# A change to a kernel

A Trainium2 kernel in Tile for eight cores. Each change is traced through the code before it is run; then its result is given, and at the end why.

## The inputs

From the reference program:

~~~python
kernel_name = 'mk_cond_seq_d2_seqx_r2_0f648b'
~~~

The reference program's inputs, by name, type and shape, before any split over the cores:

~~~text
x: bfloat16 [8, 512, 512]
fside_BxS_0: bfloat16 [8, 512]
cond_1024: bfloat16 [8, 512]
L0_cond_Wq: bfloat16 [512, 512]
L0_cond_bq: bfloat16 [512]
L0_cond_Wk: bfloat16 [512, 512]
L0_cond_bk: bfloat16 [512]
L0_cond_Wv: bfloat16 [512, 512]
L0_cond_bv: bfloat16 [512]
L0_cond_W1: bfloat16 [512, 2048]
L0_cond_b1: bfloat16 [2048]
L0_cond_W2: bfloat16 [2048, 512]
L0_cond_b2: bfloat16 [512]
L0_cond_Wc: bfloat16 [1024, 3072]
L0_cond_bc: bfloat16 [3072]
L0_cond_ln1_g: bfloat16 [512]
L0_cond_ln1_b: bfloat16 [512]
L0_cond_ln2_g: bfloat16 [512]
L0_cond_ln2_b: bfloat16 [512]
L1_cond_norm1_g: bfloat16 [512]
L1_cond_norm1_b: bfloat16 [512]
L1_cond_Wq: bfloat16 [512, 512]
L1_cond_Wk: bfloat16 [512, 512]
L1_cond_Wv: bfloat16 [512, 512]
L1_cond_Wo: bfloat16 [512, 512]
L1_cond_norm2_g: bfloat16 [512]
L1_cond_norm2_b: bfloat16 [512]
L1_cond_W1: bfloat16 [512, 2048]
L1_cond_W2: bfloat16 [2048, 512]
L1_cond_ada_W: bfloat16 [512, 3072]
L1_cond_ada_b: bfloat16 [3072]
~~~

## The kernel

This version passes the check below.

~~~python
import numpy as np
import ml_dtypes
from concourse import bass, mybir
AF = mybir.ActivationFunctionType
ALU = mybir.AluOpType
AX = mybir.AxisListType
BF = mybir.dt.bfloat16
F32 = mybir.dt.float32
I32 = mybir.dt.int32
ALL = ("core_a", "core_b", "hbm")
GROUPS = [list(range(8))]
EPS = 1e-5
def input_shard_spec():
    return {
        "x": (ALL, None, None),
        "L0_cond_Wc": (None, ALL),
        "L0_cond_bc": (ALL,),
        "L1_cond_ada_W": (None, ALL),
        "L1_cond_ada_b": (ALL,),
    }
def _constants():
    ident = np.eye(128, dtype=np.float32)
    rot = np.zeros((128, 128), np.float32)
    for h in range(4):
        for j in range(16):
            rot[32 * h + 2 * j + 1, 32 * h + j] = -1.0
            rot[32 * h + 2 * j, 32 * h + 16 + j] = 1.0
    inv = 1.0 / 10000.0 ** (np.arange(0, 32, 2, dtype=np.float32) / 32)
    fr = np.outer(np.arange(512, dtype=np.float32), inv)
    emb = np.concatenate([fr, fr], -1)
    cos = np.tile(np.cos(emb).T, (4, 1))
    sin = np.tile(np.sin(emb).T, (4, 1))
    sel = np.zeros((2, 128, 128), np.float32)
    one = np.zeros((2, 128, 32), np.float32)
    blk = np.zeros((128, 32), np.float32)
    for e in range(2):
        one[e, :, 16 * e:16 * e + 16] = 1.0
        for h in range(4):
            sel[e, 32 * h + 16 * e, 32 * h:32 * h + 32] = 1.0
    for h in range(4):
        blk[32 * h:32 * h + 32, 8 * h:8 * h + 8] = 1.0
    return np.concatenate([ident, rot, cos, sin, sel[0], sel[1], one[0], one[1], blk], 1).astype(ml_dtypes.bfloat16)
def kernel(tc, ins, outs):
    nc = tc.nc
    out = outs[0]
    V, S, G, T = nc.vector, nc.scalar, nc.gpsimd, nc.tensor
    from contextlib import ExitStack
    with ExitStack() as es:
        wp = es.enter_context(tc.sbuf_pool(name="wp", bufs=1))
        ap_ = es.enter_context(tc.sbuf_pool(name="ap", bufs=1))
        rp = es.enter_context(tc.sbuf_pool(name="rp", bufs=2))
        pp = es.enter_context(tc.psum_pool(name="pp", bufs=1))
        ps2 = es.enter_context(tc.psum_pool(name="ps2", bufs=2))
        mmn = [0]
        def mm_tile(dt=F32, shape=(128, 512), n=4):
            mmn[0] += 1
            return pp.tile(list(shape), dt, name=f"mm{mmn[0] % n}")
        cst = wp.tile([128, 1632], BF, name="cst")
        tcr = wp.tile([16, 512], BF, name="tcr")
        wc = wp.tile([128, 8, 384], BF, name="wc")
        ada = wp.tile([128, 4, 384], BF, name="ada")
        xin = wp.tile([128, 4, 512], BF, name="xin")
        b2row = wp.tile([1, 512], BF, name="b2row")
        cdr = nc.inline_tensor(_constants(), name="kconst")
        def wtile(name, kt, n, tag=None):
            return wp.tile([128, kt, n], BF, name=tag or "w_" + name)
        def wload(t, name, eng, step=None):
            kt = t.shape[1]
            src = ins[name][:, :].rearrange("(k p) n -> p k n", p=128)
            step = step or kt
            for a in range(0, kt, step):
                eng.dma_start(t[:, a:a + step, :], src[:, a:a + step, :])
            return t
        nc.sync.dma_start(tcr[0:8, :], ins["fside_BxS_0"][:, :])
        nc.scalar.dma_start(tcr[8:16, :], ins["cond_1024"][:, :])
        nc.sync.dma_start(cst[:, 0:128], cdr[:, 0:128])
        voff = {}
        def vload(names, nm, eng):
            rows = sum(ins[n].shape[0] // 128 for n in names)
            t = wp.tile([rows, 128], BF, name="vr" + nm)
            r = 0
            for n in names:
                k = ins[n].shape[0] // 128
                voff[n] = (nm, r)
                eng.dma_start(t[r:r + k, :], ins[n][:].rearrange("(k p) -> k p", p=128))
                r += k
            return t
        vra = vload(["L0_cond_bc", "L0_cond_ln1_g", "L0_cond_ln1_b", "L0_cond_bq", "L0_cond_bv"], "a", nc.gpsimd)
        wload(wc, "L0_cond_Wc", nc.scalar, 8)
        xv = ins["x"][0, :, :].rearrange("(t p) d -> p t d", p=128)
        nc.sync.dma_start(xin[:, 0:2, :], xv[:, 0:2, :])
        wq0 = wload(wtile("L0_cond_Wq", 4, 512), "L0_cond_Wq", nc.scalar)
        wk0 = wload(wtile("L0_cond_Wk", 4, 512), "L0_cond_Wk", nc.sync)
        nc.sync.dma_start(xin[:, 2:4, :], xv[:, 2:4, :])
        vrb = vload(["L1_cond_ada_b", "L0_cond_ln2_g", "L0_cond_ln2_b", "L1_cond_norm1_g", "L1_cond_norm1_b",
                     "L1_cond_norm2_g", "L1_cond_norm2_b", "L0_cond_b1"], "b", nc.gpsimd)
        wv0 = wload(wtile("L0_cond_Wv", 4, 512), "L0_cond_Wv", nc.sync)
        wload(ada, "L1_cond_ada_W", nc.sync)
        nc.sync.dma_start(b2row[:], ins["L0_cond_b2"][:].unsqueeze(0))
        w10 = wload(wtile("L0_cond_W1", 4, 2048), "L0_cond_W1", nc.sync, 2)
        nc.sync.dma_start(cst[:, 128:1632], cdr[:, 128:1632])
        w20 = wload(wtile("L0_cond_W2", 16, 512), "L0_cond_W2", nc.sync, 8)
        wq1 = wload(wtile("L1_cond_Wq", 4, 512, "w_L0_cond_Wq"), "L1_cond_Wq", nc.sync)
        wk1 = wload(wtile("L1_cond_Wk", 4, 512, "w_L0_cond_Wk"), "L1_cond_Wk", nc.sync)
        wv1 = wload(wtile("L1_cond_Wv", 4, 512, "w_L0_cond_Wv"), "L1_cond_Wv", nc.sync)
        wo1 = wload(wtile("L1_cond_Wo", 4, 512, "wc"), "L1_cond_Wo", nc.sync)
        w21 = wload(wtile("L1_cond_W2", 16, 512), "L1_cond_W2", nc.sync, 8)
        w11 = wload(wtile("L1_cond_W1", 4, 2048), "L1_cond_W1", nc.sync, 2)
        ident = cst[:, 0:128]
        rotm = cst[:, 128:256]
        cosT = cst[:, 256:768]
        sinT = cst[:, 768:1280]
        sel = [cst[:, 1280:1408], cst[:, 1408:1536]]
        onesel = [cst[:, 1536:1568], cst[:, 1568:1600]]
        blk = cst[:, 1600:1632]
        ones = ap_.tile([64, 128], BF, name="ones")
        G.memset(ones[:], 1.0)
        tcp = mm_tile(BF, (128, 4, 16))
        for i in range(4):
            T.transpose(tcp[:, i, :], tcr[:, 128 * i:128 * i + 128], ident[0:16, 0:16])
        tcT = ap_.tile([128, 4, 16], BF, name="tcT")
        V.tensor_copy(tcT[:], tcp[:])
        vcols = {}
        def vtrans(vr, nm):
            rows = vr.shape[0]
            vps = mm_tile(BF, (128, rows))
            T.transpose(vps[:], vr[:], ident[0:rows, 0:rows])
            vcols[nm] = ap_.tile([128, rows], F32, name="vcol" + nm)
            V.tensor_copy(vcols[nm][:], vps[:])
        def vc(name, k=4):
            nm, r = voff[name]
            return vcols[nm][:, r:r + k]
        def exchange(cps, bias, l):
            ccm = ap_.tile([128, 8, 3], F32, name=f"ccm{l}")
            V.tensor_tensor(ccm[:], cps[:].rearrange("p n b -> p b n"),
                            bias.unsqueeze(1).to_broadcast([128, 8, 3]), ALU.add)
            cca = ap_.tile([128, 8, 3], F32, name=f"cca{l}")
            with tc.collective(replica_groups=GROUPS, shared_outs=[cca[:]], sems=1) as cc:
                (recv,) = cc.sems
                inc = cc.remote_dma_broadcast_einops(cca[:], ccm[:], remote_sem=recv,
                                                     rearrange="R P S F -> S P R F")
                cc.wait_inc(recv, inc, acquire=[cca[:]])
            return cca
        vtrans(vra, "a")
        cps = mm_tile(F32, (128, 3, 8))
        for n in range(3):
            for k in range(8):
                T.matmul(cps[:, n, :], wc[:, k, 128 * n:128 * n + 128],
                         tcT[:, k % 4, (0 if k < 4 else 8):(8 if k < 4 else 16)],
                         start=k == 0, stop=k == 7)
        cnds = {0: exchange(cps, vc("L0_cond_bc", 3), 0)}
        def chunk(l, i):
            return cnds[l][:].rearrange("p s n -> p (s n)")[:, 4 * i:4 * i + 4]
        def affine(l, gi, bi, gname, bname, nm):
            ab = ap_.tile([128, 2, 4], F32, name="ab_" + nm)
            sc = ap_.tile([128, 4], F32, name="sc_" + nm)
            V.tensor_scalar(sc[:], chunk(l, gi), 1.0, None, ALU.add)
            V.scalar_tensor_tensor(ab[:, 0, :], sc[:], 0.0625, vc(gname), ALU.mult, ALU.mult)
            V.tensor_tensor(ab[:, 1, :], sc[:], vc(bname), ALU.mult)
            V.tensor_tensor(ab[:, 1, :], ab[:, 1, :], chunk(l, bi), ALU.add)
            return ab
        def ln_begin():
            return rp.tile([128, 2, 2, 6], F32, name="st", bufs=3)
        def ln_end(st, nch, xs):
            mv = rp.tile([128, 2, 2], F32, name="mv")
            for t in range(2):
                V.bn_aggr(mv[:, t, :], st[:, t, 0:nch, :].rearrange("p a b -> p (a b)"))
            vh = rp.tile([128, 2], F32, name="vh")
            y = rp.tile([128, 2], F32, name="y")
            t1 = rp.tile([128, 2], F32, name="t1")
            V.tensor_scalar(vh[:], mv[:, :, 1], EPS, None, ALU.add)
            V.tensor_scalar(y[:].bitcast(I32), vh[:].bitcast(I32), -0.5, float(0x5F3759DF), ALU.mult, ALU.add)
            for c in (3.0, 12.0):
                V.tensor_tensor(t1[:], y[:], y[:], ALU.mult)
                V.tensor_tensor(t1[:], t1[:], vh[:], ALU.mult)
                V.scalar_tensor_tensor(y[:], t1[:], c, y[:], ALU.subtract, ALU.mult)
            zs = []
            for t in range(2):
                z = rp.tile([128, 512], BF, name="z", bufs=4)
                V.tensor_scalar(z[:], xs[t], mv[:, t, 0:1], y[:, t:t + 1], ALU.subtract, ALU.mult)
                zs.append(z)
            return zs
        def to_feat(zs, ab, dst, hh, n=4):
            tp = mm_tile(BF, (128, 4, 256), n)
            for t in range(2):
                for i in range(4):
                    T.transpose(tp[:, i, 128 * t:128 * t + 128], zs[t][:, 128 * i:128 * i + 128], ident)
            for i in range(4):
                d = dst[:, i, 256 * hh:256 * hh + 256]
                if i % 2 == 0 or n < 4:
                    V.tensor_scalar(d, tp[:, i, :], ab[:, 0, i:i + 1], ab[:, 1, i:i + 1], ALU.mult, ALU.add)
                else:
                    S.activation(d, tp[:, i, :], AF.Identity, bias=ab[:, 1, i:i + 1], scale=ab[:, 0, i:i + 1])
        def bcast(col, nm):
            cb = rp.tile([128, 4], BF, name="cb")
            V.tensor_copy(cb[:], col)
            bp = mm_tile()
            for i in range(4):
                T.matmul(bp[:, 128 * i:128 * i + 128], cb[:, i:i + 1].to_broadcast([128, 128]), ident,
                         start=True, stop=True)
            t = ap_.tile([128, 512], BF, name=nm)
            S.copy(t[:], bp[:])
            return t
        zs0 = []
        for hh in range(2):
            st = ln_begin()
            for t in range(2):
                V.bn_stats(st[:, t, 0, :], xin[:, 2 * hh + t, :])
            zs0.append(ln_end(st, 1, [xin[:, 2 * hh + t, :] for t in range(2)]))
        def wtrans(w, nm):
            wt = ap_.tile([128, 4, 512], BF, name=nm)
            for j in range(4):
                tp = mm_tile(BF, (128, 4, 128))
                for i in range(4):
                    T.transpose(tp[:, i, :], w[:, i, 128 * j:128 * j + 128], ident)
                (V.tensor_copy if j % 2 == 0 else S.copy)(wt[:, j, :], tp[:].rearrange("p a b -> p (a b)"))
            return wt
        wqT = wtrans(wq0, "wqT")
        wkT = wtrans(wk0, "wkT")
        bqc = ap_.tile([128, 4], BF, name="bqc")
        V.tensor_copy(bqc[:], vc("L0_cond_bq"))
        mw = ap_.tile([128, 4, 512], BF, name="mw")
        for i in range(4):
            mp = mm_tile()
            for j in range(4):
                T.matmul(mp[:], wqT[:, j, 128 * i:128 * i + 128], wkT[:, j, :], start=j == 0, stop=j == 3)
            (V.tensor_copy if i % 2 == 0 else S.copy)(mw[:, i, :], mp[:])
        up = mm_tile(F32, (128, 4))
        for i in range(4):
            for j in range(4):
                T.matmul(up[:, i:i + 1], wkT[:, j, 128 * i:128 * i + 128], bqc[:, j:j + 1],
                         start=j == 0, stop=j == 3)
        uc = ap_.tile([128, 4], F32, name="uc")
        sc0 = 1.0 / float(np.sqrt(np.float32(512)))
        V.tensor_scalar(uc[:], up[:], sc0, None, ALU.mult)
        ab1 = affine(0, 1, 2, "L0_cond_ln1_g", "L0_cond_ln1_b", "l0a")
        hT = ap_.tile([128, 4, 512], BF, name="hT")
        for hh in range(2):
            to_feat(zs0[hh], ab1, hT, hh)
        gT = ap_.tile([128, 4, 512], BF, name="gT")
        for i in range(4):
            gp = mm_tile()
            for j in range(4):
                T.matmul(gp[:], mw[:, j, 128 * i:128 * i + 128], hT[:, j, :], start=j == 0, stop=j == 3)
            if i % 2 == 0:
                V.tensor_scalar(gT[:, i, :], gp[:], sc0, uc[:, i:i + 1], ALU.mult, ALU.add)
            else:
                S.activation(gT[:, i, :], gp[:], AF.Identity, bias=uc[:, i:i + 1], scale=sc0)
        a1b = bcast(chunk(0, 0), "a1b")
        abv = rp.tile([128, 4], F32, name="abv")
        V.tensor_tensor(abv[:], chunk(0, 0), vc("L0_cond_bv"), ALU.mult)
        abvb = bcast(abv[:], "abvb")
        xb = [ap_.tile([128, 512], F32, name=f"xb{t}") for t in range(4)]
        for t in range(4):
            G.tensor_tensor(xb[t][:], xin[:, t, :], abvb[:], ALU.add)
        rinv = ap_.tile([128, 4], F32, name="rinv")
        v0 = ap_.tile([128, 4, 512], BF, name="v0")
        prs = []
        def l0_scores(t):
            sp = mm_tile()
            for j in range(4):
                T.matmul(sp[:], gT[:, j, 128 * t:128 * t + 128], hT[:, j, :], start=j == 0, stop=j == 3)
            nm = rp.tile([128, 1], F32, name="nm")
            V.reduce_max(nm[:], sp[:], axis=AX.X, negate=True)
            pr = rp.tile([128, 512], BF, name="pr", bufs=4)
            rs = rp.tile([128, 1], F32, name="rs")
            S.activation(pr[:], sp[:], AF.Exp, bias=nm[:], accum_out=rs[:])
            V.reciprocal(rinv[:, t:t + 1], rs[:])
            prs.append(pr)
        def l0_v(t):
            vp = ps2.tile([128, 512], F32, name="s2")
            for j in range(4):
                T.matmul(vp[:], hT[:, j, 128 * t:128 * t + 128], wv0[:, j, :], start=j == 0, stop=j == 3)
            V.tensor_tensor(v0[:, t, :], vp[:], a1b[:], ALU.mult)
        pTs = []
        def l0_pt(t):
            tp = mm_tile(BF, (128, 4, 128))
            for k in range(4):
                T.transpose(tp[:, k, :], prs[t][:, 128 * k:128 * k + 128], ident)
            pT = ap_.tile([128, 4, 128], BF, name=f"pT{t}")
            S.copy(pT[:], tp[:])
            pTs.append(pT)
        l0_scores(0)
        l0_scores(1)
        for t in range(4):
            l0_v(t)
        l0_pt(0)
        l0_pt(1)
        l0_scores(2)
        l0_scores(3)
        gdum = ap_.tile([128, 1], F32, name="gdum")
        S.activation(gdum[:], prs[3][:, 0:1], AF.Gelu)
        ab2 = affine(0, 4, 5, "L0_cond_ln2_g", "L0_cond_ln2_b", "l0b") if False else None
        h2T = ap_.tile([128, 4, 512], BF, name="h2T")
        def l0_pv(hh):
            st = ln_begin()
            for t in (2 * hh, 2 * hh + 1):
                op = mm_tile()
                for k in range(4):
                    T.matmul(op[:], pTs[t][:, k, :], v0[:, k, :], start=k == 0, stop=k == 3)
                V.scalar_tensor_tensor(xb[t][:], op[:], rinv[:, t:t + 1], xb[t][:], ALU.mult, ALU.add)
                V.bn_stats(st[:, t % 2, 0, :], xb[t][:])
            return ln_end(st, 1, [xb[2 * hh + t][:] for t in range(2)])
        vtrans(vrb, "b")
        ab2 = affine(0, 4, 5, "L0_cond_ln2_g", "L0_cond_ln2_b", "l0b")
        zsa = l0_pv(0)
        l0_pt(2)
        l0_pt(3)
        to_feat(zsa, ab2, h2T, 0)
        zsb = l0_pv(1)
        a2b = bcast(chunk(0, 3), "a2b")
        to_feat(zsb, ab2, h2T, 1)
        th = ap_.tile([128, 4, 8], F32, name="th")
        S.activation(th[:], tcT[:, :, 8:16], AF.Tanh, scale=0.5)
        V.tensor_scalar(th[:], th[:], 0.5, 0.5, ALU.mult, ALU.add)
        sil = ap_.tile([128, 4, 8], BF, name="sil")
        V.tensor_tensor(sil[:], th[:], tcT[:, :, 8:16], ALU.mult)
        cps1 = mm_tile(F32, (128, 3, 8))
        for n in range(3):
            for k in range(4):
                T.matmul(cps1[:, n, :], ada[:, k, 128 * n:128 * n + 128], sil[:, k, :],
                         start=k == 0, stop=k == 3)
        cnds[1] = exchange(cps1, vc("L1_cond_ada_b", 3), 1)
        h1T = ap_.tile([128, 16, 512], BF, name="h1T")
        nb1, b1o = voff["L0_cond_b1"]
        def mlp1(w, src, hh, bias):
            for f4 in range(4):
                fp = ps2.tile([128, 4, 256], F32, name="s2")
                for q in range(4):
                    f = 4 * f4 + q
                    for j in range(4):
                        T.matmul(fp[:, q, :], w[:, j, 128 * f:128 * f + 128], src[:, j, 256 * hh:256 * hh + 256],
                                 start=j == 0, stop=j == 3)
                    if bias:
                        S.activation(h1T[:, f, 256 * hh:256 * hh + 256], fp[:, q, :], AF.Gelu,
                                     bias=vcols[nb1][:, b1o + f:b1o + f + 1])
                if not bias:
                    S.activation(h1T[:, 4 * f4:4 * f4 + 4, 256 * hh:256 * hh + 256], fp[:], AF.Gelu)
        mlp1(w10, h2T, 0, True)
        mlp1(w10, h2T, 1, True)
        ab3 = affine(1, 1, 0, "L1_cond_norm1_g", "L1_cond_norm1_b", "l1a")
        ab4 = affine(1, 4, 3, "L1_cond_norm2_g", "L1_cond_norm2_b", "l1b")
        gm1 = bcast(chunk(1, 2), "gm1")
        gm2 = bcast(chunk(1, 5), "gm2")
        xnT = ap_.tile([128, 4, 512], BF, name="wqT")
        edum = ap_.tile([128, 1], F32, name="edum")
        for hh in range(2):
            st = ln_begin()
            for t in (2 * hh, 2 * hh + 1):
                op = mm_tile()
                T.matmul(op[:], ones[0:1, :], b2row[:], start=True, stop=False)
                for f in range(16):
                    T.matmul(op[:], h1T[:, f, 128 * t:128 * t + 128], w20[:, f, :], start=False, stop=f == 15)
                gb = rp.tile([128, 512], BF, name="gb")
                for c in range(2):
                    cs = slice(256 * c, 256 * c + 256)
                    S.activation(gb[:, cs], op[:, cs], AF.Gelu)
                    V.tensor_tensor(gb[:, cs], gb[:, cs], a2b[:, cs], ALU.mult)
                    V.tensor_tensor(xb[t][:, cs], gb[:, cs], xb[t][:, cs], ALU.add)
                    V.bn_stats(st[:, t % 2, c, :], xb[t][:, cs])
            if hh == 1:
                S.activation(edum[:], gb[:, 511:512], AF.Exp, scale=0.0)
            zs = ln_end(st, 2, [xb[2 * hh + t][:] for t in range(2)])
            to_feat(zs, ab3, xnT, hh)
        for k in range(4):
            G.tensor_tensor(wo1[:, k, :], wo1[:, k, :], gm1[:], ALU.mult)
        for k in range(16):
            G.tensor_tensor(w21[:, k, :], w21[:, k, :], gm2[:], ALU.mult)
        v1 = ap_.tile([128, 4, 512], BF, name="wkT")
        attT = ap_.tile([128, 4, 512], BF, name="mw")
        qrT = ap_.tile([128, 4, 512], BF, name="hT")
        krT = ap_.tile([128, 4, 512], BF, name="gT")
        safe = ap_.tile([128, 4], F32, name="safe")
        sc1 = float(32 ** -0.5)
        LIM = 80.0 / sc1
        def proj(w, g, split):
            qp = mm_tile(n=2)
            step = 256 if split else 512
            for a in range(0, 512, step):
                for j in range(4):
                    T.matmul(qp[:, a:a + step], w[:, j, 128 * g:128 * g + 128], xnT[:, j, a:a + step],
                             start=j == 0, stop=j == 3)
            qb = rp.tile([128, 512], BF, name="qb", bufs=3)
            V.tensor_copy(qb[:], qp[:])
            return qb
        def rope(qb, dst, fast):
            rpp = mm_tile(n=2)
            T.matmul(rpp[:], rotm, qb[:], start=True, stop=True)
            ta = rp.tile([128, 512], BF, name="ta")
            tb = rp.tile([128, 512], BF, name="tb")
            E = V if fast else G
            E.tensor_tensor(ta[:], qb[:], cosT, ALU.mult)
            V.tensor_tensor(tb[:], rpp[:], sinT, ALU.mult)
            E.tensor_tensor(dst, ta[:], tb[:], ALU.add)
            sq = rp.tile([128, 512], BF, name="sq")
            if fast:
                S.activation(sq[:], dst, AF.Square)
            else:
                G.tensor_tensor(sq[:], dst, dst, ALU.mult)
            return sq
        def qk(g, split=False):
            qb = proj(wq1, g, split)
            kb = proj(wk1, g, split)
            if g == 0:
                for t in range(4):
                    vp = ps2.tile([128, 512], F32, name="s2")
                    for j in range(4):
                        T.matmul(vp[:], xnT[:, j, 128 * t:128 * t + 128], wv1[:, j, :], start=j == 0, stop=j == 3)
                    S.copy(v1[:, t, :], vp[:])
            sqs = [rope(qb, qrT[:, g, :], g == 0), rope(kb, krT[:, g, :], g == 0)]
            nq = mm_tile(n=2)
            for e in range(2):
                T.matmul(nq[32 * e:32 * e + 32, :], blk, sqs[e][:], start=True, stop=True, tile_position=(0, 32 * e))
            mx = rp.tile([64, 1], F32, name="mx")
            V.reduce_max(mx[:], nq[0:64, :], axis=AX.X)
            fl = rp.tile([64, 1], BF, name="fl")
            V.tensor_scalar(fl[:], mx[:], LIM, None, ALU.is_gt)
            T.matmul(nq[:, 0:1], ones[:], fl[:], start=True, stop=True)
            V.tensor_scalar(safe[:, g:g + 1], nq[:, 0:1], 0.5, sc1, ALU.is_lt, ALU.mult)
        class Half:
            pass
        def attn(H, hh, g):
            qs = slice(256 * hh, 256 * hh + 256)
            e = g % 2
            if g == 0:
                H.pv = pp.tile([128, 2, 256], F32, name="mm2")
                H.sm = pp.tile([128, 2, 256], F32, name="mm3")
                H.ps = {}
            for kp in range(2):
                pes = []
                for pr in range(2):
                    sp = ps2.tile([128, 2, 2, 256], F32, name="s2")
                    for kk in range(2):
                        k = 2 * kp + kk
                        for hl in range(2):
                            h = 2 * pr + hl
                            T.matmul(sp[:, hl, kk, :], krT[32 * h:32 * h + 32, g, 128 * k:128 * k + 128],
                                     qrT[32 * h:32 * h + 32, g, qs], start=True, stop=True)
                    pe = rp.tile([128, 2, 2, 256], BF, name="pe", bufs=6)
                    S.activation(pe[:], sp[:], AF.Exp, scale=safe[:, g:g + 1])
                    pes.append(pe)
                H.last = pes[1]
                for kk in range(2):
                    k = 2 * kp + kk
                    for h in range(4):
                        T.matmul(H.pv[32 * h:32 * h + 32, e, :], v1[:, k, 128 * g + 32 * h:128 * g + 32 * h + 32],
                                 pes[h // 2][:, h % 2, kk, :], start=k == 0, stop=k == 3, tile_position=(0, 32 * h))
                    for h in range(4):
                        T.matmul(H.sm[32 * h:32 * h + 32, g // 2, :], onesel[e], pes[h // 2][:, h % 2, kk, :],
                                 start=k == 0 and e == 0, stop=k == 3 and e == 1, tile_position=(0, 32 * h))
            pvs = rp.tile([128, 256], F32, name="pvs", bufs=4)
            V.tensor_copy(pvs[:], H.pv[:, e, :])
            H.ps[g] = pvs
            if e == 1:
                rib = rp.tile([128, 256], BF, name="rib")
                with nc.allow_low_precision(reason="softmax normaliser feeds a bf16 product"):
                    V.reciprocal(rib[:], H.sm[:, g // 2, :])
                for gg in (g - 1, g):
                    bc = mm_tile(n=2)
                    T.matmul(bc[:, 0:256], sel[gg % 2], rib[:], start=True, stop=True)
                    V.tensor_tensor(attT[:, gg, qs], H.ps[gg][:], bc[:, 0:256], ALU.mult)
        def wo_ln(hh, n):
            st = ln_begin()
            for t in (2 * hh, 2 * hh + 1):
                op = mm_tile(n=n)
                for g in range(4):
                    T.matmul(op[:], attT[:, g, 128 * t:128 * t + 128], wo1[:, g, :], start=g == 0, stop=g == 3)
                for c in range(2):
                    cs = slice(256 * c, 256 * c + 256)
                    V.tensor_tensor(xb[t][:, cs], op[:, cs], xb[t][:, cs], ALU.add)
                    V.bn_stats(st[:, t % 2, c, :], xb[t][:, cs])
            zs = ln_end(st, 2, [xb[2 * hh + t][:] for t in range(2)])
            to_feat(zs, ab4, h2T, hh, n)
        qk(0, True)
        H0, H1 = Half(), Half()
        for g in range(4):
            attn(H0, 0, g)
            if g < 3:
                qk(g + 1)
        for g in range(4):
            attn(H1, 1, g)
        one1 = ap_.tile([128, 1], F32, name="one1")
        S.activation(one1[:], H1.last[:, 1, 1, 255:256], AF.Identity, scale=0.0, bias=1.0)
        wo_ln(0, 2)
        pre = ap_.tile([128, 16, 256], BF, name="pre")
        for f2 in range(8):
            fp = mm_tile(F32, (128, 2, 256), 2)
            for q in range(2):
                f = 2 * f2 + q
                for j in range(4):
                    T.matmul(fp[:, q, :], w11[:, j, 128 * f:128 * f + 128], h2T[:, j, 0:256],
                             start=j == 0, stop=j == 3)
            V.tensor_copy(pre[:, 2 * f2:2 * f2 + 2, :], fp[:])
        for f4 in range(4):
            S.activation(h1T[:, 4 * f4:4 * f4 + 4, 0:256], pre[:, 4 * f4:4 * f4 + 4, :], AF.Gelu, scale=one1[:])
        wo_ln(1, 4)
        def mlp2(hh):
            evs = wp.tile([128, 2, 8, 512], BF, name=("w_L0_cond_W1", "w_L0_cond_W2")[hh])
            for t in (2 * hh, 2 * hh + 1):
                op = mm_tile()
                for f in range(16):
                    T.matmul(op[:], h1T[:, f, 128 * t:128 * t + 128], w21[:, f, :], start=f == 0, stop=f == 15)
                mine = ap_.tile([128, 512], BF, name=f"mine{t}")
                V.tensor_tensor(mine[:], op[:], xb[t][:], ALU.add)
                every = evs[:, t % 2, :, :]
                with tc.collective(replica_groups=GROUPS, shared_outs=[every], sems=1) as cc:
                    (recv,) = cc.sems
                    inc = cc.remote_dma_broadcast_einops(every, mine[:], remote_sem=recv,
                                                         repeat="R p f -> S p R f")
                    cc.wait_inc(recv, inc, acquire=[every])
                nc.sync.dma_start(out[:, 128 * t:128 * t + 128, :].rearrange("r p f -> p r f"), every)
        mlp2(0)
        mlp1(w11, h2T, 1, False)
        mlp2(1)
~~~

## The check

Each version is built for the chip and then run in the instruction-level simulator with its race detector on. The run must end, and the outputs must be finite and agree with the reference within bounds. A version can fail by a data race, a semaphore race, a deadlock, NaN or inf, wrong values, a read of memory that it has not written, or a refusal by the build. The simulator fills memory that was never written with NaN and refuses most reads of bytes that still belong to an earlier tile. Tile gives a tile its slot at its first write; tiles of one tag take their slots in the order in which the code first writes them, while other ready work may be reordered; a deadlock over slots is found when the kernel is built.

## Change 1, to the kernel above

~~~diff
--- before.py
+++ after.py
@@ -71,6 +71,11 @@
             for a in range(0, kt, step):
                 eng.dma_start(t[:, a:a + step, :], src[:, a:a + step, :])
             return t
+        wz = ap_.tile([128, 640], BF, name="wz")
+        V.memset(wz[:], 0.0)
+        wzp = mm_tile()
+        for i in range(14):
+            T.matmul(wzp[:], wz[:, 0:128], wz[:, 128:640], start=True, stop=True)
         nc.sync.dma_start(tcr[0:8, :], ins["fside_BxS_0"][:, :])
         nc.scalar.dma_start(tcr[8:16, :], ins["cond_1024"][:, :])
         nc.sync.dma_start(cst[:, 0:128], cdr[:, 0:128])
@@ -86,26 +91,30 @@
                 r += k
             return t
         vra = vload(["L0_cond_bc", "L0_cond_ln1_g", "L0_cond_ln1_b", "L0_cond_bq", "L0_cond_bv"], "a", nc.gpsimd)
-        wload(wc, "L0_cond_Wc", nc.scalar, 8)
         xv = ins["x"][0, :, :].rearrange("(t p) d -> p t d", p=128)
-        nc.sync.dma_start(xin[:, 0:2, :], xv[:, 0:2, :])
-        wq0 = wload(wtile("L0_cond_Wq", 4, 512), "L0_cond_Wq", nc.scalar)
-        wk0 = wload(wtile("L0_cond_Wk", 4, 512), "L0_cond_Wk", nc.sync)
+        wcv = ins["L0_cond_Wc"][:, :].rearrange("(k p) n -> p k n", p=128)
+        nc.scalar.dma_start(xin[:, 0:2, :], xv[:, 0:2, :])
+        wq0 = wload(wtile("L0_cond_Wq", 4, 512), "L0_cond_Wq", nc.sync, 2)
+        nc.scalar.dma_start(wc[:, 0:2, :], wcv[:, 0:2, :])
+        nc.scalar.dma_start(wc[:, 2:4, :], wcv[:, 2:4, :])
+        nc.sync.dma_start(wc[:, 4:6, :], wcv[:, 4:6, :])
+        nc.sync.dma_start(wc[:, 6:8, :], wcv[:, 6:8, :])
+        wk0 = wload(wtile("L0_cond_Wk", 4, 512), "L0_cond_Wk", nc.sync, 2)
         nc.sync.dma_start(xin[:, 2:4, :], xv[:, 2:4, :])
+        wv0 = wload(wtile("L0_cond_Wv", 4, 512), "L0_cond_Wv", nc.sync, 1)
+        wload(ada, "L1_cond_ada_W", nc.sync, 1)
         vrb = vload(["L1_cond_ada_b", "L0_cond_ln2_g", "L0_cond_ln2_b", "L1_cond_norm1_g", "L1_cond_norm1_b",
-                     "L1_cond_norm2_g", "L1_cond_norm2_b", "L0_cond_b1"], "b", nc.gpsimd)
-        wv0 = wload(wtile("L0_cond_Wv", 4, 512), "L0_cond_Wv", nc.sync)
-        wload(ada, "L1_cond_ada_W", nc.sync)
+                     "L1_cond_norm2_g", "L1_cond_norm2_b", "L0_cond_b1"], "b", nc.sync)
         nc.sync.dma_start(b2row[:], ins["L0_cond_b2"][:].unsqueeze(0))
-        w10 = wload(wtile("L0_cond_W1", 4, 2048), "L0_cond_W1", nc.sync, 2)
+        w10 = wload(wtile("L0_cond_W1", 4, 2048), "L0_cond_W1", nc.sync, 1)
         nc.sync.dma_start(cst[:, 128:1632], cdr[:, 128:1632])
-        w20 = wload(wtile("L0_cond_W2", 16, 512), "L0_cond_W2", nc.sync, 8)
+        w20 = wload(wtile("L0_cond_W2", 16, 512), "L0_cond_W2", nc.sync, 4)
         wq1 = wload(wtile("L1_cond_Wq", 4, 512, "w_L0_cond_Wq"), "L1_cond_Wq", nc.sync)
         wk1 = wload(wtile("L1_cond_Wk", 4, 512, "w_L0_cond_Wk"), "L1_cond_Wk", nc.sync)
         wv1 = wload(wtile("L1_cond_Wv", 4, 512, "w_L0_cond_Wv"), "L1_cond_Wv", nc.sync)
         wo1 = wload(wtile("L1_cond_Wo", 4, 512, "wc"), "L1_cond_Wo", nc.sync)
-        w21 = wload(wtile("L1_cond_W2", 16, 512), "L1_cond_W2", nc.sync, 8)
-        w11 = wload(wtile("L1_cond_W1", 4, 2048), "L1_cond_W1", nc.sync, 2)
+        w21 = wload(wtile("L1_cond_W2", 16, 512), "L1_cond_W2", nc.sync, 4)
+        w11 = wload(wtile("L1_cond_W1", 4, 2048), "L1_cond_W1", nc.sync, 1)
         ident = cst[:, 0:128]
         rotm = cst[:, 128:256]
         cosT = cst[:, 256:768]
@@ -181,16 +190,19 @@
                 zs.append(z)
             return zs
         def to_feat(zs, ab, dst, hh, n=4):
-            tp = mm_tile(BF, (128, 4, 256), n)
-            for t in range(2):
-                for i in range(4):
-                    T.transpose(tp[:, i, 128 * t:128 * t + 128], zs[t][:, 128 * i:128 * i + 128], ident)
-            for i in range(4):
-                d = dst[:, i, 256 * hh:256 * hh + 256]
-                if i % 2 == 0 or n < 4:
-                    V.tensor_scalar(d, tp[:, i, :], ab[:, 0, i:i + 1], ab[:, 1, i:i + 1], ALU.mult, ALU.add)
-                else:
-                    S.activation(d, tp[:, i, :], AF.Identity, bias=ab[:, 1, i:i + 1], scale=ab[:, 0, i:i + 1])
+            for u in range(2):
+                tp = mm_tile(BF, (128, 2, 256), n)
+                for t in range(2):
+                    for i in range(2):
+                        T.transpose(tp[:, i, 128 * t:128 * t + 128],
+                                    zs[t][:, 128 * (2 * u + i):128 * (2 * u + i) + 128], ident)
+                for i in range(2):
+                    f = 2 * u + i
+                    d = dst[:, f, 256 * hh:256 * hh + 256]
+                    if u == 0 or n < 4:
+                        V.tensor_scalar(d, tp[:, i, :], ab[:, 0, f:f + 1], ab[:, 1, f:f + 1], ALU.mult, ALU.add)
+                    else:
+                        S.activation(d, tp[:, i, :], AF.Identity, bias=ab[:, 1, f:f + 1], scale=ab[:, 0, f:f + 1])
         def bcast(col, nm):
             cb = rp.tile([128, 4], BF, name="cb")
             V.tensor_copy(cb[:], col)
@@ -280,17 +292,18 @@
             pT = ap_.tile([128, 4, 128], BF, name=f"pT{t}")
             S.copy(pT[:], tp[:])
             pTs.append(pT)
+        l0_v(0)
         l0_scores(0)
+        l0_v(1)
         l0_scores(1)
-        for t in range(4):
-            l0_v(t)
+        l0_v(2)
+        l0_scores(2)
+        l0_v(3)
+        l0_scores(3)
         l0_pt(0)
         l0_pt(1)
-        l0_scores(2)
-        l0_scores(3)
         gdum = ap_.tile([128, 1], F32, name="gdum")
         S.activation(gdum[:], prs[3][:, 0:1], AF.Gelu)
-        ab2 = affine(0, 4, 5, "L0_cond_ln2_g", "L0_cond_ln2_b", "l0b") if False else None
         h2T = ap_.tile([128, 4, 512], BF, name="h2T")
         def l0_pv(hh):
             st = ln_begin()
@@ -342,9 +355,21 @@
         ab4 = affine(1, 4, 3, "L1_cond_norm2_g", "L1_cond_norm2_b", "l1b")
         gm1 = bcast(chunk(1, 2), "gm1")
         gm2 = bcast(chunk(1, 5), "gm2")
+        for k in range(4):
+            G.tensor_tensor(wo1[:, k, :], wo1[:, k, :], gm1[:], ALU.mult)
+        for k in range(16):
+            G.tensor_tensor(w21[:, k, :], w21[:, k, :], gm2[:], ALU.mult)
         xnT = ap_.tile([128, 4, 512], BF, name="wqT")
         edum = ap_.tile([128, 1], F32, name="edum")
-        for hh in range(2):
+        v1 = ap_.tile([128, 4, 512], BF, name="wkT")
+        attT = ap_.tile([128, 4, 512], BF, name="mw")
+        qrT = ap_.tile([128, 4, 512], BF, name="hT")
+        krT = ap_.tile([128, 4, 512], BF, name="gT")
+        safe = ap_.tile([128, 5], F32, name="safe")
+        sc1 = float(32 ** -0.5)
+        LIM = 80.0 / sc1
+        A, B, ALLC = slice(0, 256), slice(256, 512), slice(0, 512)
+        def l0_mlp2(hh):
             st = ln_begin()
             for t in (2 * hh, 2 * hh + 1):
                 op = mm_tile()
@@ -360,130 +385,144 @@
                     V.bn_stats(st[:, t % 2, c, :], xb[t][:, cs])
             if hh == 1:
                 S.activation(edum[:], gb[:, 511:512], AF.Exp, scale=0.0)
-            zs = ln_end(st, 2, [xb[2 * hh + t][:] for t in range(2)])
-            to_feat(zs, ab3, xnT, hh)
-        for k in range(4):
-            G.tensor_tensor(wo1[:, k, :], wo1[:, k, :], gm1[:], ALU.mult)
-        for k in range(16):
-            G.tensor_tensor(w21[:, k, :], w21[:, k, :], gm2[:], ALU.mult)
-        v1 = ap_.tile([128, 4, 512], BF, name="wkT")
-        attT = ap_.tile([128, 4, 512], BF, name="mw")
-        qrT = ap_.tile([128, 4, 512], BF, name="hT")
-        krT = ap_.tile([128, 4, 512], BF, name="gT")
-        safe = ap_.tile([128, 4], F32, name="safe")
-        sc1 = float(32 ** -0.5)
-        LIM = 80.0 / sc1
-        def proj(w, g, split):
-            qp = mm_tile(n=2)
-            step = 256 if split else 512
-            for a in range(0, 512, step):
-                for j in range(4):
-                    T.matmul(qp[:, a:a + step], w[:, j, 128 * g:128 * g + 128], xnT[:, j, a:a + step],
-                             start=j == 0, stop=j == 3)
-            qb = rp.tile([128, 512], BF, name="qb", bufs=3)
-            V.tensor_copy(qb[:], qp[:])
+            return ln_end(st, 2, [xb[2 * hh + t][:] for t in range(2)])
+        def proj(w, g, cs, eng):
+            n = cs.stop - cs.start
+            qp = mm_tile(F32, (128, n), 2)
+            for j in range(4):
+                T.matmul(qp[:], w[:, j, 128 * g:128 * g + 128], xnT[:, j, cs], start=j == 0, stop=j == 3)
+            qb = rp.tile([128, n], BF, name="qb", bufs=4)
+            (S.copy if eng is S else V.tensor_copy)(qb[:], qp[:])
             return qb
-        def rope(qb, dst, fast):
-            rpp = mm_tile(n=2)
+        def rope(qb, dst, cs, fast):
+            n = cs.stop - cs.start
+            rpp = mm_tile(F32, (128, n), 2)
             T.matmul(rpp[:], rotm, qb[:], start=True, stop=True)
-            ta = rp.tile([128, 512], BF, name="ta")
-            tb = rp.tile([128, 512], BF, name="tb")
+            ta = rp.tile([128, n], BF, name="ta")
+            tb = rp.tile([128, n], BF, name="tb")
             E = V if fast else G
-            E.tensor_tensor(ta[:], qb[:], cosT, ALU.mult)
-            V.tensor_tensor(tb[:], rpp[:], sinT, ALU.mult)
-            E.tensor_tensor(dst, ta[:], tb[:], ALU.add)
-            sq = rp.tile([128, 512], BF, name="sq")
+            V.tensor_tensor(ta[:], qb[:], cosT[:, cs], ALU.mult)
+            V.tensor_tensor(tb[:], rpp[:], sinT[:, cs], ALU.mult)
+            E.tensor_tensor(dst[:, cs], ta[:], tb[:], ALU.add)
+            sq = rp.tile([128, n], BF, name="sq", bufs=3)
             if fast:
-                S.activation(sq[:], dst, AF.Square)
+                S.activation(sq[:], dst[:, cs], AF.Square)
             else:
-                G.tensor_tensor(sq[:], dst, dst, ALU.mult)
+                G.tensor_tensor(sq[:], dst[:, cs], dst[:, cs], ALU.mult)
             return sq
-        def qk(g, split=False):
-            qb = proj(wq1, g, split)
-            kb = proj(wk1, g, split)
-            if g == 0:
-                for t in range(4):
-                    vp = ps2.tile([128, 512], F32, name="s2")
-                    for j in range(4):
-                        T.matmul(vp[:], xnT[:, j, 128 * t:128 * t + 128], wv1[:, j, :], start=j == 0, stop=j == 3)
-                    S.copy(v1[:, t, :], vp[:])
-            sqs = [rope(qb, qrT[:, g, :], g == 0), rope(kb, krT[:, g, :], g == 0)]
-            nq = mm_tile(n=2)
+        fls = {}
+        def check(key, sqs, prior, col):
+            n = sqs[0].shape[1]
+            nq = mm_tile(F32, (128, n), 2)
             for e in range(2):
                 T.matmul(nq[32 * e:32 * e + 32, :], blk, sqs[e][:], start=True, stop=True, tile_position=(0, 32 * e))
             mx = rp.tile([64, 1], F32, name="mx")
             V.reduce_max(mx[:], nq[0:64, :], axis=AX.X)
             fl = rp.tile([64, 1], BF, name="fl")
             V.tensor_scalar(fl[:], mx[:], LIM, None, ALU.is_gt)
-            T.matmul(nq[:, 0:1], ones[:], fl[:], start=True, stop=True)
-            V.tensor_scalar(safe[:, g:g + 1], nq[:, 0:1], 0.5, sc1, ALU.is_lt, ALU.mult)
-        class Half:
+            fls[key] = fl
+            seq = [fls[p] for p in prior] + [fl]
+            for i, f in enumerate(seq):
+                T.matmul(nq[:, 0:1], ones[:], f[:], start=i == 0, stop=i == len(seq) - 1)
+            V.tensor_scalar(safe[:, col:col + 1], nq[:, 0:1], 0.5, sc1, ALU.is_lt, ALU.mult)
+        def vproj(t):
+            vp = ps2.tile([128, 512], F32, name="s2")
+            for j in range(4):
+                T.matmul(vp[:], xnT[:, j, 128 * t:128 * t + 128], wv1[:, j, :], start=j == 0, stop=j == 3)
+            S.copy(v1[:, t, :], vp[:])
+        class St:
             pass
-        def attn(H, hh, g):
-            qs = slice(256 * hh, 256 * hh + 256)
-            e = g % 2
-            if g == 0:
-                H.pv = pp.tile([128, 2, 256], F32, name="mm2")
-                H.sm = pp.tile([128, 2, 256], F32, name="mm3")
-                H.ps = {}
-            for kp in range(2):
-                pes = []
-                for pr in range(2):
-                    sp = ps2.tile([128, 2, 2, 256], F32, name="s2")
-                    for kk in range(2):
-                        k = 2 * kp + kk
-                        for hl in range(2):
-                            h = 2 * pr + hl
-                            T.matmul(sp[:, hl, kk, :], krT[32 * h:32 * h + 32, g, 128 * k:128 * k + 128],
-                                     qrT[32 * h:32 * h + 32, g, qs], start=True, stop=True)
-                    pe = rp.tile([128, 2, 2, 256], BF, name="pe", bufs=6)
-                    S.activation(pe[:], sp[:], AF.Exp, scale=safe[:, g:g + 1])
-                    pes.append(pe)
-                H.last = pes[1]
+        H = [St(), St()]
+        for h_ in H:
+            h_.ps = {}
+        last = St()
+        def scores(hh, g, kp):
+            qs = B if hh else A
+            scol = 4 if (hh, g, kp) == (0, 0, 0) else g
+            pes = []
+            for pr in range(2):
+                sp = ps2.tile([128, 2, 2, 256], F32, name="s2")
                 for kk in range(2):
                     k = 2 * kp + kk
-                    for h in range(4):
-                        T.matmul(H.pv[32 * h:32 * h + 32, e, :], v1[:, k, 128 * g + 32 * h:128 * g + 32 * h + 32],
-                                 pes[h // 2][:, h % 2, kk, :], start=k == 0, stop=k == 3, tile_position=(0, 32 * h))
-                    for h in range(4):
-                        T.matmul(H.sm[32 * h:32 * h + 32, g // 2, :], onesel[e], pes[h // 2][:, h % 2, kk, :],
-                                 start=k == 0 and e == 0, stop=k == 3 and e == 1, tile_position=(0, 32 * h))
-            pvs = rp.tile([128, 256], F32, name="pvs", bufs=4)
-            V.tensor_copy(pvs[:], H.pv[:, e, :])
-            H.ps[g] = pvs
-            if e == 1:
-                rib = rp.tile([128, 256], BF, name="rib")
-                with nc.allow_low_precision(reason="softmax normaliser feeds a bf16 product"):
-                    V.reciprocal(rib[:], H.sm[:, g // 2, :])
-                for gg in (g - 1, g):
-                    bc = mm_tile(n=2)
-                    T.matmul(bc[:, 0:256], sel[gg % 2], rib[:], start=True, stop=True)
-                    V.tensor_tensor(attT[:, gg, qs], H.ps[gg][:], bc[:, 0:256], ALU.mult)
-        def wo_ln(hh, n):
-            st = ln_begin()
-            for t in (2 * hh, 2 * hh + 1):
-                op = mm_tile(n=n)
-                for g in range(4):
-                    T.matmul(op[:], attT[:, g, 128 * t:128 * t + 128], wo1[:, g, :], start=g == 0, stop=g == 3)
-                for c in range(2):
-                    cs = slice(256 * c, 256 * c + 256)
-                    V.tensor_tensor(xb[t][:, cs], op[:, cs], xb[t][:, cs], ALU.add)
-                    V.bn_stats(st[:, t % 2, c, :], xb[t][:, cs])
-            zs = ln_end(st, 2, [xb[2 * hh + t][:] for t in range(2)])
-            to_feat(zs, ab4, h2T, hh, n)
-        qk(0, True)
-        H0, H1 = Half(), Half()
-        for g in range(4):
-            attn(H0, 0, g)
-            if g < 3:
-                qk(g + 1)
-        for g in range(4):
-            attn(H1, 1, g)
-        one1 = ap_.tile([128, 1], F32, name="one1")
-        S.activation(one1[:], H1.last[:, 1, 1, 255:256], AF.Identity, scale=0.0, bias=1.0)
-        wo_ln(0, 2)
-        pre = ap_.tile([128, 16, 256], BF, name="pre")
-        for f2 in range(8):
+                    for hl in range(2):
+                        h = 2 * pr + hl
+                        T.matmul(sp[:, hl, kk, :], krT[32 * h:32 * h + 32, g, 128 * k:128 * k + 128],
+                                 qrT[32 * h:32 * h + 32, g, qs], start=True, stop=True)
+                pe = rp.tile([128, 2, 2, 256], BF, name="pe", bufs=6)
+                S.activation(pe[:], sp[:], AF.Exp, scale=safe[:, scol:scol + 1])
+                pes.append(pe)
+            last.pe = pes[1]
+            return pes
+        def pvsum(hh, g, kp, pes):
+            e = g % 2
+            hf = H[hh]
+            if kp == 0:
+                hf.pv = pp.tile([128, 256], F32, name="mm2")
+                if e == 0:
+                    hf.sm = pp.tile([128, 256], F32, name="mm3")
+            for kk in range(2):
+                k = 2 * kp + kk
+                for h in range(4):
+                    T.matmul(hf.pv[32 * h:32 * h + 32, :], v1[:, k, 128 * g + 32 * h:128 * g + 32 * h + 32],
+                             pes[h // 2][:, h % 2, kk, :], start=k == 0, stop=k == 3, tile_position=(0, 32 * h))
+                for h in range(4):
+                    T.matmul(hf.sm[32 * h:32 * h + 32, :], onesel[e], pes[h // 2][:, h % 2, kk, :],
+                             start=k == 0 and e == 0, stop=k == 3 and e == 1, tile_position=(0, 32 * h))
+            if kp == 1:
+                pvs = rp.tile([128, 256], F32, name="pvs", bufs=4)
+                V.tensor_copy(pvs[:], hf.pv[:])
+                hf.ps[g] = pvs
+                if e == 1:
+                    hf.sms = rp.tile([128, 256], F32, name="sms")
+                    V.tensor_copy(hf.sms[:], hf.sm[:])
+        def normalise(hh, p):
+            hf = H[hh]
+            qs = B if hh else A
+            rib = rp.tile([128, 256], BF, name="rib")
+            with nc.allow_low_precision(reason="softmax normaliser feeds a bf16 product"):
+                V.reciprocal(rib[:], hf.sms[:])
+            for gg in (2 * p, 2 * p + 1):
+                bc = mm_tile(F32, (128, 256), 2)
+                T.matmul(bc[:], sel[gg % 2], rib[:], start=True, stop=True)
+                V.tensor_tensor(attT[:, gg, qs], hf.ps[gg][:], bc[:], ALU.mult)
+        def wo(st, t, n):
+            op = mm_tile(n=n)
+            for g in range(4):
+                T.matmul(op[:], attT[:, g, 128 * t:128 * t + 128], wo1[:, g, :], start=g == 0, stop=g == 3)
+            for c in range(2):
+                cs = slice(256 * c, 256 * c + 256)
+                V.tensor_tensor(xb[t][:, cs], op[:, cs], xb[t][:, cs], ALU.add)
+                V.bn_stats(st[:, t % 2, c, :], xb[t][:, cs])
+        zs = l0_mlp2(0)
+        to_feat(zs, ab3, xnT, 0)
+        zs = l0_mlp2(1)
+        vproj(0)
+        vproj(1)
+        sqa = [rope(proj(wq1, 0, A, V), qrT[:, 0, :], A, True), rope(proj(wk1, 0, A, V), krT[:, 0, :], A, True)]
+        to_feat(zs, ab3, xnT, 1)
+        check("a", sqa, [], 4)
+        P = {}
+        sqk = rope(proj(wk1, 0, B, V), krT[:, 0, :], B, True)
+        P[0] = scores(0, 0, 0)
+        sqq = rope(proj(wq1, 0, B, V), qrT[:, 0, :], B, True)
+        check("b", [sqq, sqk], ["a"], 0)
+        vproj(2)
+        vproj(3)
+        qkb = {}
+        def p12(g):
+            if g < 4:
+                qkb[g] = (proj(wq1, g, ALLC, S), proj(wk1, g, ALLC, V))
+        def p34(g):
+            if g < 4:
+                qb, kb = qkb[g]
+                qkb[g] = [rope(qb, qrT[:, g, :], ALLC, False), rope(kb, krT[:, g, :], ALLC, False)]
+        def p5(g):
+            if g < 4:
+                check(g, qkb[g], [], g)
+        units = [(hh, g, kp) for hh in range(2) for g in range(4) for kp in range(2)]
+        pre = wp.tile([128, 16, 256], BF, name="w_L0_cond_W2")
+        lnA = St()
+        def mlp1a(f2):
             fp = mm_tile(F32, (128, 2, 256), 2)
             for q in range(2):
                 f = 2 * f2 + q
@@ -491,9 +530,42 @@
                     T.matmul(fp[:, q, :], w11[:, j, 128 * f:128 * f + 128], h2T[:, j, 0:256],
                              start=j == 0, stop=j == 3)
             V.tensor_copy(pre[:, 2 * f2:2 * f2 + 2, :], fp[:])
+        def lnstart():
+            lnA.st = ln_begin()
+            wo(lnA.st, 0, 2)
+        def lnmid():
+            wo(lnA.st, 1, 2)
+            lnA.zs = ln_end(lnA.st, 2, [xb[0][:], xb[1][:]])
+        fill = {
+            (0, 0, 0): [lambda: p12(1), lambda: p34(1)],
+            (0, 0, 1): [lambda: p5(1), lambda: p12(2)],
+            (0, 1, 0): [lambda: p34(2)],
+            (0, 1, 1): [lambda: p5(2), lambda: p12(3)],
+            (0, 2, 0): [lambda: normalise(0, 0), lambda: p34(3)],
+            (0, 2, 1): [lambda: p5(3)],
+            (1, 0, 0): [lambda: normalise(0, 1)],
+            (1, 0, 1): [lnstart],
+            (1, 1, 0): [lnmid],
+            (1, 2, 0): [lambda: to_feat(lnA.zs, ab4, h2T, 0, 2), lambda: normalise(1, 0), lambda: mlp1a(0)],
+            (1, 2, 1): [lambda: mlp1a(1), lambda: mlp1a(2)],
+            (1, 3, 0): [lambda: mlp1a(3), lambda: mlp1a(4)],
+            (1, 3, 1): [lambda: mlp1a(5), lambda: mlp1a(6), lambda: mlp1a(7)],
+        }
+        for i, u in enumerate(units):
+            if i + 1 < len(units):
+                P[i + 1] = scores(*units[i + 1])
+            pvsum(*u, P.pop(i))
+            for f in fill.get(u, []):
+                f()
+        one1 = ap_.tile([128, 1], F32, name="one1")
+        S.activation(one1[:], last.pe[:, 1, 1, 255:256], AF.Identity, scale=0.0, bias=1.0)
         for f4 in range(4):
             S.activation(h1T[:, 4 * f4:4 * f4 + 4, 0:256], pre[:, 4 * f4:4 * f4 + 4, :], AF.Gelu, scale=one1[:])
-        wo_ln(1, 4)
+        normalise(1, 1)
+        st = ln_begin()
+        wo(st, 2, 4)
+        wo(st, 3, 4)
+        zs = ln_end(st, 2, [xb[2][:], xb[3][:]])
         def mlp2(hh):
             evs = wp.tile([128, 2, 8, 512], BF, name=("w_L0_cond_W1", "w_L0_cond_W2")[hh])
             for t in (2 * hh, 2 * hh + 1):
@@ -510,5 +582,6 @@
                     cc.wait_inc(recv, inc, acquire=[every])
                 nc.sync.dma_start(out[:, 128 * t:128 * t + 128, :].rearrange("r p f -> p r f"), every)
         mlp2(0)
+        to_feat(zs, ab4, h2T, 1)
         mlp1(w11, h2T, 1, False)
         mlp2(1)
~~~

### Trace

1. Hunks in order.
 a. `wz` [128,640] BF in `ap_`, `V.memset`, and 14 matmuls into `wzp` (an `mm` tag, one bank).
 b. Loads: `wc`, `xin`, `wq0` and others are cut into smaller DMAs or moved between the sync and scalar queues; `vrb` moves from gpsimd to sync.
 c. `to_feat`: two PSUM tiles (128,2,256) in place of one (128,4,256).
 d. Layer 0: `l0_v` and `l0_scores` are interleaved; the dead `ab2` line is dropped.
 e. The `wo1` and `w21` scaling on `G` is hoisted; `safe` grows from 4 to 5 columns; slices `A`, `B`, `ALLC` are new.
 f. `l0_mlp2` becomes a function; `proj`, `rope`, `check`, `vproj`, `scores`, `pvsum`, `normalise` and `wo` replace `qk`, `attn` and `wo_ln`. Tags: `qb` 4, `sq` 3, `sms` 2, `pvs` 4, `pe` 6, `mm2` and `mm3`.
 g. `pre` moves to tag `w_L0_cond_W2`; a `fill` table and a `units` loop drive the second attention.
 h. Tail: `normalise(1, 1)`, `wo` for tiles 2 and 3, and the second `to_feat` after `mlp2(0)`.

2. Hunk a. Are the `wzp` operands legal? Stationary `wz[:, 0:128]`, moving `wz[:, 128:640]` with 512 columns, output 512 fp32 = 2048 B, one bank. All 640 columns are set by the memset before. Nothing reads `wzp`, and each matmul has `start=True`. Closed.

3. Hunk b. Does every byte still arrive? `wc` is written 0:2, 2:4, 4:6, 6:8, which covers all 8 planes. `wload` with steps 1, 2 or 4 divides kt = 4 or 16 exactly. `xin` is written 0:2 and 2:4. `vrb` keeps its rows 3+4+4+4+4+4+4+16 = 43. Closed by these ranges.

4. Hunk c. For u = 0 features 0,1 and for u = 1 features 2,3 are transposed from `zs[t][:, 128 * (2 * u + i):...]` and written to `dst[:, f, ...]` with `ab[:, 0, f:f + 1]`. The index `f = 2 * u + i` agrees on source, target and scalar. A tile takes 2×256×2 = 1024 B, within a bank. Closed.

5. Hunk d. `l0_pv` reads all of `v0` and `pTs[t]`, `l0_pt(t)` reads `prs[t]`, and `pr` has 4 buffers for four tiles. The calls still precede their readers. Closed.

6. Space. Added: `wz` 1280 B, one `qb` 1024, one `sq` 1024, two `sms` 2048: 5376 B. Removed: `pre` from `ap_`, 16×256×2 = 8192 B. The total shrinks. PSUM stays at four one-bank `mm` tags and two two-bank `s2` slots, 8 banks.

7. Slots in hunks f and g. Tag `w_L0_cond_W2` has writers `w20`, then `pre` (`mlp1a`), then `evs` of `mlp2(1)`; `w20` is last read in `l0_mlp2(1)` and `pre` in the Gelu before `mlp2(0)`. `pv` takes `mm2` per g and is copied to `pvs` at kp 1 before the next g; `sm` takes `mm3` per pair and is copied to `sms`. With `n=2`, `mm_tile` only alternates `mm0` and `mm1`. `pe` has at most four live of six. `fl`: "a" and "b" fit two buffers, and "a" is last read in `check("b", ...)`. No cycle found.

8. Question: are `qrT`, `krT` and `safe` all written before each `scores` call? First trip, before the loop: `check("a", sqa, [], 4)` writes `safe[:, 4:5]`. `P[0] = scores(0, 0, 0)` has `scol` = 4, reads k tiles 0 and 1 (columns 0:256) and q columns 0:256, all written by `sqa`. Good. Then `check("b", [sqq, sqk], ["a"], 0)` writes column 0.

9. Loop, i = 0, u = (0,0,0): `scores(0, 0, 1)` reads `safe[:, 0:1]` and k columns 256:512, written. `pvsum` follows, then the fill: `p12(1)`, `p34(1)` write `qrT[:, 1, :]` and `krT[:, 1, :]`.

10. Loop, i = 1, u = (0,0,1). The body begins with `P[i + 1] = scores(*units[i + 1])`, and `units[2]` is (0,1,0). There `scol = 4 if (hh, g, kp) == (0, 0, 0) else g` gives 1, so `S.activation(pe[:], sp[:], AF.Exp, scale=safe[:, scol:scol + 1])` reads `safe[:, 1:2]`. Who has written column 1? Only `check(1, qkb[1], [], 1)`, through `p5(1)`. That call sits in `(0, 0, 1): [lambda: p5(1), lambda: p12(2)]`, and `for f in fill.get(u, [])` runs it after `scores` and after `pvsum` in the same trip. The read comes before the write in the code.

11. Could another writer or a reorder rescue it? `safe` is one `ap_` tile under its own tag, and only `check` writes it; columns written so far are 4 and 0. The read precedes the write in the traced order, so the dependency recorded is write-after-read: VectorE's write of column 1 has to follow ScalarE's read. Scheduling cannot put the write first. The tile itself has been written elsewhere, so its slot exists, while these 4 bytes per partition have not been.

12. Same pattern again: i = 3 issues `scores(0, 2, 0)` before `p5(2)`; i = 5 issues `scores(0, 3, 0)` before `p5(3)`. Last trip for hh = 1: all columns are written by then. In the removed code `qk(g + 1)` stood before `attn` of g + 1, so the scale was there in time.

13. Effect. The Trainium skill's ScalarE page says ACTIVATE takes a per-partition pointer scale, applied as `fma(x, scale, bias)`, and that NaN goes to NaN for exp. With never-written memory filled with NaN, `pe` of (0,1,0) would be NaN and would pass into `pv`, `sm` and `attT`.

14. Remaining places. `normalise(0, 0)` at i = 4 has `sms` from i = 3; `lnstart` at i = 9 follows `normalise(0, 1)` at i = 8; `to_feat` into `h2T` at i = 12 precedes `mlp1a(0)`. In the tail, `to_feat(zs, ab4, h2T, 1)` precedes `mlp1(w11, h2T, 1, False)`. No further fault.

15. Forecast: the read of `safe[:, 1:2]` at i = 1 is certain on every schedule and is the first fault met. Its nature is a read of bytes never written; NaN is its consequence, so an NaN report is the nearest alternative.

Verdict before the run: it reads memory that it has not written, or goes out of bounds (chance of passing: 3 in 100).

### Result

The version read memory that it had not written, or went out of bounds.

~~~text
concourse.bass_interp.WorkerFailure: Worker process crashed during simulation: 1 (exit code 1), 2 (exit code 1), 3 (exit code 1), 4 (exit code 1), 5 (exit code 1), 6 (exit code 1), 7 (exit code 1), 8 (exit code 1)
Worker 1 raised RuntimeError: Attempt to read data for sbuf tensor safe_937 (id: 121) accessed memory that's uninitialized
(The other workers' errors are in this exception's `raised`, and on stderr.)
~~~

## Trying a fix

Steps 10 to 12 found it: the uninitialized sbuf tensor `safe_937` is the `safe` tile, whose column 1 `scores(0, 1, 0)` reads before `p5(1)`. Columns 2 and 3 repeat the slip. Each `p5(g)` must close the preceding unit's fill, right after `p34(g)`.

~~~diff
--- before.py
+++ after.py
@@ -538,10 +538,9 @@
             lnA.zs = ln_end(lnA.st, 2, [xb[0][:], xb[1][:]])
         fill = {
-            (0, 0, 0): [lambda: p12(1), lambda: p34(1)],
-            (0, 0, 1): [lambda: p5(1), lambda: p12(2)],
-            (0, 1, 0): [lambda: p34(2)],
-            (0, 1, 1): [lambda: p5(2), lambda: p12(3)],
-            (0, 2, 0): [lambda: normalise(0, 0), lambda: p34(3)],
-            (0, 2, 1): [lambda: p5(3)],
+            (0, 0, 0): [lambda: p12(1), lambda: p34(1), lambda: p5(1)],
+            (0, 0, 1): [lambda: p12(2)],
+            (0, 1, 0): [lambda: p34(2), lambda: p5(2)],
+            (0, 1, 1): [lambda: p12(3)],
+            (0, 2, 0): [lambda: normalise(0, 0), lambda: p34(3), lambda: p5(3)],
             (1, 0, 0): [lambda: normalise(0, 1)],
             (1, 0, 1): [lnstart],
~~~

Columns 1, 2 and 3 are now written in trips 0, 2 and 4, ahead of their first reads in trips 1, 3 and 5. No tile is added, and the two `sq` tiles of a group are consumed right after they are made, so three buffers still suffice. The `nq` tiles keep alternating between `mm0` and `mm1` with no overlap in code order. The remaining risk is a fault in the later loop or tail that the early stop hid. Chance of passing: 89 in 100.

The patched version passed the check.

The run confirms that the uninitialized read is gone and that nothing later fails the check; the patched version was not run on a chip. The patch cures the fault: the scale is computed before it is read. It gives up some filler: `check(g, ...)` now directly follows `p34(g)`, with no `scores` or `pvsum` between them in the code. Calling `check` at the end of `p34` would mend the same place.

## Why change 1 failed

A lookahead issue moves the first read of its operands one trip earlier, so whatever fills them must stand before that earlier read in the code: ahead of the loop, in an earlier trip, or ahead of the read in the same trip. Tile takes dependencies from the order in which the code is traced; a write traced after a read waits for it and cannot supply it. Before the change `qk(g + 1)`, scale included, was complete before the attention of that group began.

A chip can be harmed too: by the code, the exponential for those units takes its scale from whatever bytes lie there, and wrong probabilities reach `attT` unless those bytes happen to hold the right scale.

The trace in hindsight. The forecast was right. Steps 10 and 11 decided it, and both hold, as do the later cases of step 12. Recounted: 5376 B added against 8192 B removed, 43 rows in `vrb`. The result settles the doubt left in step 15, whether the run stops at the read or shows NaN later: it stops at the read. The patched version, which differs from the failing one only in where `p5` is called, bears out that steps 2 to 7 and 14 hide no further failure under the check.

To carry over. When a loop is software-pipelined so that the next unit's work is issued before the current unit's filler, list for each small per-unit operand, such as a scale column, which trip writes it and which trip first reads it; where both are in one trip, check that the write stands first.
